# A change to a kernel

A Trainium2 kernel in raw Bass. Each change is traced through the code before it is run; then its result is given, and at the end why.

## The inputs

From the reference program:

~~~python
kernel_name = 'mk_gnn_resnorm_d2_gnn_r32_d7b6f4'
~~~

The reference program's inputs, by name, type and shape:

~~~text
x: float32 [3125, 64]
src: int32 [100000]
dst: int32 [100000]
edge_attr_16: float32 [100000, 16]
L0_gnn_W_att: float32 [64, 16]
L0_gnn_W_i: float32 [64, 64]
L0_gnn_b_i: float32 [64]
L0_gnn_W_j: float32 [64, 64]
L0_gnn_b_j: float32 [64]
L0_gnn_W_v: float32 [64, 64]
L0_gnn_b_v: float32 [64]
L0_gnn_res_dense_W: float32 [3, 64, 64]
L0_gnn_res_dense_b: float32 [3, 64]
L0_gnn_res_res_W: float32 [3, 64, 64]
L0_gnn_res_res_b: float32 [3, 64]
L0_gnn_gate: float32 [64]
L1_gnn_l1_wq: float32 [64, 128]
L1_gnn_l1_bq: float32 [128]
L1_gnn_l1_wk: float32 [64, 128]
L1_gnn_l1_bk: float32 [128]
L1_gnn_l1_wv: float32 [64, 128]
L1_gnn_l1_bv: float32 [128]
L1_gnn_l1_ws: float32 [64, 64]
L1_gnn_l1_bs: float32 [64]
L1_gnn_l2_wq: float32 [64, 128]
L1_gnn_l2_bq: float32 [128]
L1_gnn_l2_wk: float32 [64, 128]
L1_gnn_l2_bk: float32 [128]
L1_gnn_l2_wv: float32 [64, 128]
L1_gnn_l2_bv: float32 [128]
L1_gnn_l2_ws: float32 [64, 64]
L1_gnn_l2_bs: float32 [64]
~~~

## The kernel

This version passes the check below. Parts that the changes do not touch are left out, as marked.

~~~python
from contextlib import ExitStack
import concourse.bass as bass
from concourse import mybir
N = 3125
E = 100000
F = 64
R = 16
P = 125
NT = N // P
G = 8
EP = 128
EJ = -(-E // (EP * 2 * G)) * 2 * G
NG = EJ // G
SHORT = E // EP
LONGS = E - EP * SHORT
TAILG = SHORT // G
assert SHORT + 1 <= EJ and TAILG == NG - 1 and LONGS % 16 == 0
HALF = (NT + 1) // 2
HC = HALF * P
LC = HC // 5
CH = 7
LOADS = 2 * 7 + 2
BLK = 4
MW = 112
D = BLK * MW
ND = CH * D
ON = ND // MW
QN = 5
QUINTS = NT // QN
SLOTS = 28
CBUFS = 3
LEAD = 3
PART = 16
PP = PART + LEAD
LAST = 2 * CH - 1
JOIN = CH
JLEAD = -11
JPP = 21
JPART = 5
EARLY = 14
INVERT = 11
BANKS = 6
EMPTY = 2.0 ** -60
STEEP = 6e28
GAP_SCALE = 4.09
GAP_BIAS = -97.2
POOLED = [k for k in range(1, CH * NT // 5) if k % 5 in (0, 2, 4)]
STEEPED = [k for k in range(CH * NT // 5) if k not in POOLED]
assert SLOTS == NT + LEAD and EARLY + 7 == JPP == NT - 4 and NT + JLEAD == EARLY
assert ND >= N and D <= 512 and MW <= P
FILLS = 50
EARLY_FILLS = 8
FIRST_FILLS = 3
ROUND = 4
FILL = -(-(N * ND + ROUND * EP) // (128 * FILLS))
FETCHED = (G // 2 - 1, G - 1)
NF = len(FETCHED)
KB = 112
HI = 5
LO = N // HI
LOW = LO + 7
PIECES = 3
VHI = HI - 1
BEHIND = 4
EARLIER = 2 * ROUND * EP
SPLIT = P // 16 * 16
BIG = 1e30
FLOOR = -1e20
HEADS = 2
EXP_LN_SET = 6
ATT = CH * NT
def build(nc, x, src, dst, edge_attr, W_att, W_i, b_i, W_j, b_j, W_v, b_v, rd_W, rd_b, rr_W, rr_b, gate,
          wq1, bq1, wk1, bk1, wv1, bv1, ws1, bs1, wq2, bq2, wk2, bk2, wv2, bv2, ws2, bs2, out):
    f32 = mybir.dt.float32
    f16 = mybir.dt.float16
    bf16 = mybir.dt.bfloat16
    i32 = mybir.dt.int32
    ALU = mybir.AluOpType
    ACT = mybir.ActivationFunctionType
    AX = mybir.AxisListType.X
    layers = [(wq1, bq1, wk1, bk1, wv1, bv1, ws1, bs1), (wq2, bq2, wk2, bk2, wv2, bv2, ws2, bs2)]
    xj_dram = nc.dram_tensor("xj_rows", [N, F], f32, kind="Internal").ap()
    cnt_dram = nc.dram_tensor("edge_counts", [128 * FILLS * FILL, 1], f32, kind="Internal").ap()
    key_dram = nc.dram_tensor("tile_keys", [EJ, EP], f32, kind="Internal").ap()
    target_dram = nc.dram_tensor("fetch_targets", [NG, NF * 5 * EP], f16, kind="Internal").ap()
    cnt_fills = cnt_dram.rearrange("(p a b) o -> p a (b o)", p=128, a=FILLS)
    cnt_rows = cnt_dram[0:N * ND, :].rearrange("(t p d) o -> p t (d o)", p=P, t=NT)
    ctx = ExitStack()
    with ctx:
        ctx.enter_context(nc.allow_non_contiguous_dma(reason="short bias columns"))
        def sb(name, cols, dt=f32):
            return ctx.enter_context(nc.sbuf_tensor(name, [128, cols], dt))
        sems = {}
        def sem(name):
            if name not in sems:
                sems[name] = ctx.enter_context(nc.semaphore(name))
            return sems[name]
        T = sb("scores", SLOTS * HEADS * D)
        XH = sb("nodes_and_gaps", QN * D + ON * F)
        X1t, Ht = XH[:, 0:QN * D], XH[:, QN * D:QN * D + ON * F]
        SKt = sb("dense_weights", 9 * 128)
        hTt = sb("h_features", ND)
        qTt = sb("q_features", ND)
        kTt = sb("k_features", ND)
        Vt = sb("v_nodes", NT * HEADS * F)
        Rt = sb("running_max", HEADS * D)
        MBt = sb("max_of_targets", HEADS * D)
        CL = sb("counts_and_logs", CBUFS * QN * D)
        WL = sb("layer_weights", 128 + 128 + 128 + 64)
        BR = sb("bias_rows", 2 * 128 + 64)
        BC = sb("bias_columns", 19)
        ident = sb("identity", 128)
        small = sb("small", 224)
        halfc = sb("half_column", 1)
        PS = ctx.enter_context(nc.psum_tensor("PS", [128, 8, 512], f32))
        def grid(t, a, off=0, b=None, parts=128):
            return t[0:parts, off:off + a * b].rearrange("p (a b) -> p a b", b=b)
        X = CL[0:P, 2000:2000 + (NT + 1) * F].rearrange("p (j h f) -> p j h f", h=2, f=F)
        X1 = X1t[0:P, 0:NT * F].rearrange("p (t f) -> p t f", f=F)
        H = Ht[0:P, 0:NT * F].rearrange("p (t f) -> p t f", f=F)
        BD = grid(SKt, 9, 0, 128)
        BDraw = grid(T, 9, 0, 128)
        xT2 = CL[:, 4600:4600 + HC]
        M = kTt[:, 0:HC]
        Z = qTt[:, 0:HC]
        LG = Vt[:, 0:HC]
        XA = hTt[:, 0:HC]
        XJ = T[:, 1200:1200 + HC]
        XJn = grid(T, NT + 1, 3000, F, P)
        cfill = CL[:, 0:FILL]
        at = [5000]
        def take(n):
            at[0] += n
            return at[0] - n
        def taken(n):
            o = take(n)
            return T[:, o:o + n]
        def taken16(n, dt):
            return taken((n + 1) // 2).bitcast(dt)
        gx = [X1t[:, u * G * F:(u + 1) * G * F] for u in range(2)]
        f8 = [taken(G * R), taken(G * R)]
        fT = taken(EP)
        Wblk = taken(G * F)
        low = hTt[:, HC:HC + (2 * ROUND - 1) * EP]
        low_pairs = taken((2 * ROUND - 1) * EP // 2)
        lowh = PS[:, 5, :].bitcast(bf16)[:, 0:(2 * ROUND - 1) * EP]
        ranked = taken16(2 * ROUND * EP, bf16).rearrange("p (s c) -> p s c", s=2)
        target_oh = taken16(NF * 5 * EP, bf16).rearrange("p (c e) -> p c e", c=NF * 5)[0:P]
        target_rows = [t[0:P, 0:NF * 5 * EP // 2].bitcast(f16) for t in (Rt, MBt)]
        target_cut = taken16(NF * 5 * EP, f16).rearrange("p (f c e) -> p f c e", f=NF, c=5)[0:NG]
        target_hi = Vt[:, HC:HC + NF * NG]
        target_lo = Vt[:, HC + NF * NG:HC + 2 * NF * NG]
        hi_matches = Vt[:, HC + 2 * NF * NG:HC + (2 + HI) * NF * NG]
        key_rows = [taken(G * EP) for _ in range(2)]
        key_turned = grid(Rt, EJ // KB, 0, EP, KB)
        o = take(R)
        Watt = T[0:F, o:o + R]
        o = take(F)
        WattT = T[0:R, o:o + F]
        iota_i = taken(LOW).bitcast(i32)
        iota_h = taken16(LOW, f16)
# ... lines 162 to 176 left out
        def col(n):
            sc[0] += n
            assert sc[0] <= 192
            return small[:, sc[0] - n:sc[0]]
# ... lines 181 to 191 left out
        rest = XJ[0:P, 0:NT * F].rearrange("p (h c f) -> p c h f", h=HI, c=5)
        rows_f32 = XJn[:, 0:NT, :].rearrange("p (h c) f -> p c h f", c=5)
        third = PIECES * HI * F // 2
        table = [t[0:P, HC + third * j:HC + third * j + third].bitcast(bf16).rearrange("p (i h f) -> p i h f", i=PIECES, h=HI)
                 for t, n in ((qTt, 3), (kTt, 2)) for j in range(n)]
        rows_out = PS[:, 7, EP:EP + HI * F]
        keys_at = [PS[0:KB, 5 + j // 4, (j % 4) * EP:(j % 4 + 1) * EP] for j in range(EJ // KB)]
        targets_at = [PS[0:NG, 7, (f + 1) * EP:(f + 2) * EP] for f in range(NF)]
        both_targets = PS[0:NG, 7, EP:(NF + 1) * EP].rearrange("p (f e) -> p f e", f=NF)
        sums = [PS[0:P, b, 0:HI * F].rearrange("p (h f) -> p h f", h=HI) for b in range(HI)]
        AGG = X
        Ts = T[0:P, :].rearrange("p (s h d) -> p s h d", s=SLOTS, h=HEADS)
        RM, MB = (t[0:P, :].rearrange("p (h d) -> p h d", h=HEADS) for t in (Rt, MBt))
        RP = PS[0:P, 6:8, 0:D]
        C5 = [CL[0:P, r * QN * D:(r + 1) * QN * D].rearrange("p (t d) -> p t d", t=QN) for r in range(CBUFS)]
        qT, kT = qTt[:, :], kTt[:, :]
        V = Vt[0:P, :].rearrange("p (t h c) -> p t h c", t=NT, h=HEADS)
        mrow = small[0:MW, 192:192 + BLK * HEADS]
        G5 = [XH[0:P, r * QN * D // 2:(r + 1) * QN * D // 2].bitcast(bf16).rearrange("p (t d) -> p t d", t=QN) for r in range(2)]
        DN, AOn = SKt[:, 0:D], SKt[:, D:2 * D]
        o = 2 * D
        head_of = SKt[:, o:o + 128]
        halves = SKt[:, o + 128:o + 192]
        ones = SKt[0:P, o + 192:o + 224]
        O = Ht[0:MW, :].rearrange("p (t f) -> p t f", t=ON)
        lnsum, lnvar = T[0:P, 9000:9000 + NT], T[0:P, 9100:9100 + NT]
        lnsq = grid(T, NT, 10000, F, P)
        osum, ovar = T[0:MW, 9000:9000 + ON], T[0:MW, 9100:9100 + ON]
        osq = grid(T, ON, 10000, F, MW)
        def rows_of(l):
            return slice(F * l, F * l + F)
        def wq_(l):
            return WL[rows_of(l), 0:128]
        def wk_(l):
            return WL[rows_of(l), 128:256]
        def wv_(l):
            return WL[rows_of(l), 256:384]
        def ws_(l):
            return WL[rows_of(l), 384:448]
        skip_and_ws = WL[:, 384:448]
        def h_(l, a, n):
            return hTt[rows_of(l), a:a + n]
        def by_vector(g, i):
            return g == LAST and i % QN in (1, 3, 4)
        shifts = {}
        for v in range(2):
            n = 0
            for g in range(2 * CH):
                for i in range(NT):
                    n += by_vector(g, i) == v
                    if by_vector(g, i) == v:
                        shifts[g, i] = n
        pairs = [PS[:, 0:3, 0:500], PS[:, 3:4, 0:P]]
        block_at = [PS[:, j // 4, (j % 4) * P:(j % 4 + 1) * P] for j in range(HALF)]
        node_at = [PS[0:P, j // 4, (j % 4) * 128:(j % 4 + 1) * 128] for j in range(HALF)]
        score_slot = [PS[0:P, 2 * r:2 * r + 2, 0:D] for r in range(2)]
        part_bank = 2 * (PP % 2)
        assert PP % 2 == JPP % 2 == 1 and JPP * P + P > (CH - 1) * D >= JPP * P
        def pause_of(g):
            return JPP if g == JOIN else PP
        def slot_of(g, i):
            return (i + (i >= pause_of(g))) % 2
        def projects(g):
            return g - 2 if g >= 2 and g not in (JOIN, JOIN + 1) else None
        AO, DEN = PS[:, 4, 0:D], PS[:, 5, 0:D]
        lin5 = PS[:, 0:5, 0:LC]
        def qk_bank(n):
            return PS[:, n % BANKS, 0:D]
        def product(stage, a):
            return PS[:, (5 * stage + a) % 8, 0:LC]
        def cols(v, a):
            return v[:, a * LC:(a + 1) * LC]
        def five(v):
            return v.rearrange("p (a b) -> p a b", a=5)
        def edge_parts(a):
            cut = LONGS * (SHORT + 1)
            return [(slice(0, LONGS), SHORT + 1, a[0:cut]), (slice(LONGS, EP), SHORT, a[cut:E])]
        def load_features(eng, g, u):
            for q, width, rows in edge_parts(edge_attr):
                v = rows.rearrange("(p j) r -> p (j r)", p=q.stop - q.start)
                n = G * R
                if isinstance(g, int) and g == TAILG:
                    n = (width - g * G) * R
                eng.dma_start(f8[u][q, 0:n], v[:, bass.ds(g * (G * R), n)]).then_inc(sem(f"f_loaded{u}"), 16)
        def load_keys(eng, g, u):
            eng.dma_start(key_rows[u].rearrange("p (o c) -> p o c", o=1),
                          key_dram.rearrange("(g s) e -> g (s e)", s=G)[bass.ds(g, 1), :].unsqueeze(0).to_broadcast([EP, 1, G * EP])
                          ).then_inc(sem(f"keys_loaded{u}"), 16)
        def load_targets(eng, g, u):
            eng.dma_start(target_rows[u].rearrange("p (o c) -> p o c", o=1),
                          target_dram[bass.ds(g, 1), :].unsqueeze(0).to_broadcast([P, 1, NF * 5 * EP])).then_inc(sem(f"targets_loaded{u}"), 16)
        def load_weights(eng, h):
            eng.wait_ge(sem("bd_zeroed"), 1)
            q = slice(64 * h, 64 * h + 64)
            for i, w in enumerate((W_i, W_j, W_v)):
                eng.dma_start(BDraw[q, i, q], w).then_inc(sem("weights_loaded"), 16)
            for i, w in ((3, rd_W), (6, rr_W)):
                eng.dma_start(BDraw[q, i:i + 3, q], w.rearrange("k g f -> g k f")).then_inc(sem("weights_loaded"), 16)
            for i, b in enumerate((b_i, b_j, b_v, gate)):
                eng.dma_start(BC[q, i:i + 1], b.rearrange("(f o) -> f o", o=1)).then_inc(sem("weights_loaded"), 16)
            for i, b in ((4, rd_b), (7, rr_b)):
                eng.dma_start(BC[q, i:i + 3], b.rearrange("k f -> f k")).then_inc(sem("weights_loaded"), 16)
        block = ctx.enter_context(nc.Block())
        @block.sync
        def _(sp):
            xv = x.rearrange("(t p) f -> p t f", p=P)
            for q in (slice(0, SPLIT), slice(SPLIT, P)):
                sp.dma_start(X[q, :, 0, :], xv[q, 0:HALF, :]).then_inc(sem("x_loaded"), 16)
                sp.dma_start(X[q, 0:NT - HALF, 1, :], xv[q, HALF:NT, :]).then_inc(sem("x_loaded"), 16)
            load_weights(sp, 0)
            sp.wait_ge(sem("edges_padded"), 2)
            for a, dest in ((src, src_i), (dst, dst_i)):
                for q, width, keys in edge_parts(a):
                    sp.dma_start(dest[q, 0:width], keys.rearrange("(p j) -> p j", p=q.stop - q.start)
                                 ).then_inc(sem("edges_loaded"), 16)
            sp.dma_start(Watt, W_att).then_inc(sem("watt_loaded"), 16)
            for u in range(2):
                load_features(sp, u, u)
            sp.wait_ge(sem("fills_set"), 1)
            for a in range(FILLS):
                if a == FIRST_FILLS:
                    sp.wait_ge(sem("wblk_zeroed"), 1)
                    sp.wait_ge(sem("wattT_copied"), 1)
                    for j in range(G):
                        sp.dma_start(Wblk[R * j:R * j + R, F * j:F * j + F], WattT).then_inc(sem("wblk_ready"), 16)
                    sp.wait_ge(sem("keys_out"), 2)
                    sp.dma_start(key_dram.rearrange("(j p) e -> p j e", p=KB), key_turned).then_inc(sem("rows_stored"), 16)
                    sp.wait_ge(sem("targets_cut"), 5)
                    sp.dma_start(target_dram.rearrange("g (c e) -> g c e", e=EP), target_cut.rearrange("p f c e -> p (f c) e")).then_inc(sem("rows_stored"), 16)
                    sp.wait_ge(sem("rows_stored"), 32)
                    for u in range(2):
                        load_keys(sp, u, u)
                        load_targets(sp, u, u)
                if a == EARLY_FILLS:
                    sp.wait_ge(sem("xj_stored"), 32)
                sp.dma_start(cnt_fills[:, a, :], cfill).then_inc(sem("counts_cleared"), 16)
            for l, (wq, bq, wk, bk, wv, bv, ws, bs) in enumerate(layers):
                for w, dest in ((wq, wq_(l)), (wk, wk_(l)), (wv, wv_(l)), (ws, ws_(l))):
                    sp.dma_start(dest, w).then_inc(sem("layer_weights"), 16)
                for b, i in ((bq, 12 + l), (bk, 14 + l)):
                    sp.dma_start(BC[:, i:i + 1], b.rearrange("(f o) -> f o", o=1)).then_inc(sem("layer_weights"), 16)
                sp.dma_start(BR[:, 128 * l:128 * l + 128], bv.rearrange("(o f) -> o f", o=1).to_broadcast([128, 128])).then_inc(sem("layer_weights"), 16)
            sp.dma_start(BC[F:128, 16:17], layers[0][7].rearrange("(f o) -> f o", o=1)).then_inc(sem("layer_weights"), 16)
            sp.dma_start(BR[:, 256:320], layers[1][7].rearrange("(o f) -> o f", o=1).to_broadcast([128, F])).then_inc(sem("layer_weights"), 16)
            sp.wait_ge(sem("count_added"), 16 * EJ)
            def load(k):
                c, g = k // QUINTS % CH, k % QUINTS
                if k == CBUFS - 1:
                    sp.wait_ge(sem("y_ready"), 5)
                if CBUFS <= k < CH * QUINTS + CBUFS:
                    sp.wait_ge(sem("gaps_stored"), 32 * (k - CBUFS + 1))
                if k >= CBUFS:
                    sp.wait_ge(sem("scored"), QN * (k - CBUFS + 1))
                for q in (slice(0, SPLIT), slice(SPLIT, P)):
                    sp.dma_start(C5[k % CBUFS][q], cnt_rows[q, g * QN:(g + 1) * QN, c * D:(c + 1) * D]).then_inc(sem(f"count_loaded{k % CBUFS}"), 16)
            def store(k):
                c, g = k // QUINTS, k % QUINTS
                if k in POOLED:
                    sp.wait_ge(sem("gap_taken"), POOLED.index(k) + 1)
                else:
                    sp.wait_ge(sem("steepened"), STEEPED.index(k) + 1)
                for q in (slice(0, SPLIT), slice(SPLIT, P)):
                    sp.dma_start(cnt_rows[q, g * QN:(g + 1) * QN, c * D:(c + 1) * D], C5[k % CBUFS][q]).then_inc(sem("gaps_stored"), 16)
            sp.wait_ge(sem("sum_blocks"), 1)
            for k in range(2 * CH * QUINTS):
                load(k)
                if CBUFS - 1 <= k < CH * QUINTS + CBUFS - 1:
                    store(k - CBUFS + 1)
            sp.wait_ge(sem("result_ready"), 1)
            full = N // MW
            sp.dma_start(out[0:full * MW, :].rearrange("(t p) f -> p t f", p=MW), O[:, 0:full, :]).then_inc(sem("stored"), 16)
            sp.dma_start(out[full * MW:N, :], O[0:N - full * MW, full, :]).then_inc(sem("stored"), 16)
            sp.wait_ge(sem("stored"), 32)
        @block.gpsimd
        def _(pool):
            nc.gpsimd.memset(BDraw, 0.0).then_inc(sem("bd_zeroed"), 1)
            nc.gpsimd.iota(src_i[:, SHORT:EJ], pattern=[[0, EJ - SHORT]], base=N, channel_multiplier=0).then_inc(sem("edges_padded"), 1)
            nc.gpsimd.memset(T[:, dst_o + SHORT:dst_o + EJ], 0.0).then_inc(sem("edges_padded"), 1)
            nc.gpsimd.memset(ident[:, :], 0.0).then_inc(sem("ident_zeroed"), 1)
            pool.wait_ge(sem("ident_zeroed"), 1)
            nc.gpsimd.affine_select(out=ident[:, :], in_=ident[:, :], compare_op=ALU.not_equal, fill=1.0, base=0,
                                    pattern=[[-1, 128]], channel_multiplier=1).then_inc(sem("ident_ready"), 1)
            nc.gpsimd.memset(Wblk, 0.0).then_inc(sem("wblk_zeroed"), 1)
            nc.gpsimd.memset(cfill, EMPTY).then_inc(sem("fills_set"), 1)
            nc.gpsimd.iota(iota_i, pattern=[[1, LOW]], base=0, channel_multiplier=0).then_inc(sem("iota_set"), 1)
            nc.gpsimd.memset(low, float(EARLIER)).then_inc(sem("low_set"), 1)
            pool.wait_ge(sem("low_set"), 1)
            nc.gpsimd.affine_select(out=low, in_=low, compare_op=ALU.is_gt, fill=1.0, base=(ROUND - 1) * EP,
                                    pattern=[[-1, (2 * ROUND - 1) * EP]], channel_multiplier=1).then_inc(sem("low_ready"), 1)
            nc.gpsimd.iota(trash_i, pattern=[[EP, ROUND]], base=N * ND, channel_multiplier=1).then_inc(sem("trash_iota"), 1)
            nc.gpsimd.iota(lane_i, pattern=[[0, 1]], base=0, channel_multiplier=1).then_inc(sem("lanes_set"), 1)
            def settled():
                pool.sem_inc(sem("pool_waited"), 1)
            def gather(g, u, s):
                pool.indirect_dma_start(gx[u][:, s * F:(s + 1) * F], None, xj_dram,
                                        bass.IndirectOffsetOnAxis(ap=dcur[u][:, s:s + 1], axis=0)
                                        ).then_inc(sem(f"gathered{u}"), 16)
            def scatter(h, s, index, value):
                if s % ROUND == 0:
                    pool.wait_ge(sem("count_added"), 16 * G * h + 16 * s)
                    settled()
                pool.indirect_dma_start(cnt_dram, bass.IndirectOffsetOnAxis(ap=index[:, s:s + 1], axis=0),
                                        value[:, s:s + 1], None, compute_op=ALU.add
                                        ).then_inc(sem("count_added"), 16)
            def group(g, u, scatters):
                pool.wait_ge(sem("targets_staged"), g + 1)
                if scatters:
                    pool.wait_ge(sem("counts_staged"), 2 * (g - BEHIND) + 2)
                settled()
                for s in range(0, G, ROUND):
                    if scatters:
                        for e in range(ROUND):
                            scatter(g - BEHIND, s + e, cidx[u], cnt[u])
                    for e in range(ROUND):
                        if s + e not in FETCHED:
                            gather(g, u, s + e)
            pool.wait_ge(sem("xj_stored"), 32)
            for g in range(BEHIND):
                group(g, g % 2, False)
            pool.wait_ge(sem("counts_cleared"), 16 * FILLS)
            with pool.Fori(BEHIND // 2, NG // 2) as k:
                for u in range(2):
                    group(2 * k + u, u, True)
            pool.wait_ge(sem("indexed"), 2 * NG)
            for h in range(NG - BEHIND, NG):
                for s in range(G):
                    scatter(h, s, cidx_all[:, h * G:(h + 1) * G], cnt_all[:, h * G:(h + 1) * G])
            def normalize(g):
                pool.wait_ge(sem("sums_out"), 2 * (g + 1))
                pool.wait_ge(sem("sums_inverted"), 2 * (g + 1))
                nc.gpsimd.tensor_tensor(AOn, AOn, DN, ALU.mult).then_inc(sem("normalized"), 1)
            def take_gap(k):
                if k in POOLED:
                    pool.wait_ge(sem("gaps_ready"), POOLED.index(k) + 1)
                    nc.gpsimd.tensor_tensor(C5[k % CBUFS], C5[k % CBUFS], G5[POOLED.index(k) % 2], ALU.subtract).then_inc(sem("gap_taken"), 1)
            take_gap(2)
            take_gap(4)
            take_gap(5)
            for g in range(2 * CH):
                pool.wait_ge(sem("max_spread"), g + 1)
                for i in range(NT):
                    k = QUINTS * (g + 1) + i // QN
                    if i in (QN, 3 * QN) and k < CH * QUINTS:
                        pool.wait_ge(sem("steepened"), STEEPED.index(k) + 1)
                    if i == 10:
                        take_gap(QUINTS * (g + 1) + 2)
                    if i == 19:
                        take_gap(QUINTS * (g + 1) + 4)
                    if not by_vector(g, i):
                        t = Ts[:, (g * NT + i) % SLOTS]
                        nc.gpsimd.tensor_tensor(t, t, MB, ALU.subtract).then_inc(sem("shifted"), 1)
                    if g == JOIN - 1 and i == 2 or projects(g + 1) is not None and i == INVERT + 3:
                        normalize(g - 1)
                take_gap(QUINTS * (g + 2))
                if g == JOIN - 1:
                    normalize(g)
                    for b in range(7):
                        n = min(4, NT - 4 * b)
                        pool.wait_ge(sem("v_copied"), 7 + b + 1)
                        v = V[:, 4 * b:4 * b + n].rearrange("p t h c -> p t (h c)")
                        nc.gpsimd.tensor_tensor(v, v, BR[0:P, 128:256].unsqueeze(1).to_broadcast([P, n, 128]), ALU.add).then_inc(sem("v_biased"), 1)
            normalize(LAST)
        @block.scalar
        def _(act):
            ssp_n, lin_n = [0], [0]
            def load_exp_ln():
                act.add_instruction(mybir.InstLoadActFuncSet(name=nc.get_next_instruction_name(), engine=mybir.EngineType.Activation, act_func_set_id=EXP_LN_SET, ins=[], outs=[]))
            load_exp_ln()
            load_weights(act, 1)
            def ssp(z):
                k = ssp_n[0]
                ssp_n[0] += 1
                act.wait_ge(sem("ssp_done"), k)
                nc.scalar.activation(LG, z, ACT.Abs).then_inc(sem("ssp_abs"), 1)
                act.wait_ge(sem("ssp_abs"), k + 1)
                nc.scalar.activation(LG, LG, ACT.Exp, scale=-1.0).then_inc(sem("ssp_exp"), 1)
                act.wait_ge(sem("ssp_exp"), k + 1)
                nc.scalar.activation(LG, LG, ACT.Ln, scale=0.5, bias=halfc[:, :]).then_inc(sem("ssp_ln"), 1)
            def lin_bias(b):
                lin_n[0] += 1
                act.wait_ge(sem("lin_done"), lin_n[0])
                act.wait_ge(sem("ssp_done"), ssp_n[0])
                nc.scalar.activation(five(Z), lin5, ACT.Identity, bias=BC[:, b:b + 1]).then_inc(sem("lin_used"), 1)
                act.wait_ge(sem("lin_used"), lin_n[0])
            act.wait_ge(sem("x_blocks"), 1)
            nc.scalar.activation(xT2[:, 0:1500].rearrange("p (a b) -> p a b", a=3), pairs[0], ACT.Copy).then_inc(sem("xT_copied"), 1)
            nc.scalar.activation(xT2[:, 1500:HC].rearrange("p (a b) -> p a b", a=1), pairs[1], ACT.Copy).then_inc(sem("xT_copied"), 1)
            act.wait_ge(sem("xT_copied"), 2)
            act.wait_ge(sem("half_set"), 1)
            ssp(xT2)
            act.wait_ge(sem("bd_in_psum"), 1)
            nc.scalar.activation(BD[:, 0:8, :].rearrange("p (a b) c -> p a (b c)", a=2), PS[:, 4:6, :], ACT.Copy).then_inc(sem("bd_ready"), 1)
            nc.scalar.activation(BD[:, 8, :], PS[:, 6, 0:128], ACT.Copy).then_inc(sem("bd_ready"), 1)
            act.wait_ge(sem("watt_in_psum"), 1)
            nc.scalar.activation(WattT, PS[0:R, 7, 0:F], ACT.Copy).then_inc(sem("wattT_copied"), 1)
            lin_bias(1)
            ssp(Z)
            act.wait_ge(sem("xj_in_psum"), 1)
            for h in range(2):
                nc.scalar.activation(XJn[:, HALF * h:HALF * h + 12, :].rearrange("p (a b) f -> p a b f", a=3),
                                     PS[0:P, 0:3, :].rearrange("p a (b h f) -> p a b h f", h=2, f=F)[:, :, :, h, :],
                                     ACT.Copy).then_inc(sem("xj_part"), 1)
                nc.scalar.activation(XJn[:, HALF * h + 12, :], PS[0:P, 3, F * h:F * h + F], ACT.Copy).then_inc(sem("xj_part"), 1)
            act.wait_ge(sem("xj_part"), 4)
            for q in (slice(0, SPLIT), slice(SPLIT, P)):
                act.dma_start(xj_dram.rearrange("(t p) f -> p t f", p=P)[q], XJn[q, 0:NT, :]).then_inc(sem("xj_stored"), 16)
            def copy_fT(g):
                act.wait_ge(sem("fT_in_psum"), g + 1)
                act.wait_ge(sem("g_in_psum"), g)
                nc.scalar.activation(fT, PS[:, 7, 0:EP], ACT.Copy).then_inc(sem("fT_copied"), 1)
            copy_fT(0)
            for c in range(5):
                nc.scalar.activation(table[c][:, 0], rows_f32[:, c], ACT.Copy).then_inc(sem("table_first"), 1)
            act.wait_ge(sem("table_rest"), 5)
            for c in range(5):
                nc.scalar.activation(table[c][:, 1], rest[:, c], ACT.Copy).then_inc(sem("table_second"), 1)
            lin_bias(0)
            ssp(Z)
            def edge_group(g, last):
                act.wait_ge(sem("messages"), g + 1)
                nc.scalar.activation(pieces[:, 0, :], msg, ACT.Copy).then_inc(sem("piece1"), 1)
                act.wait_ge(sem("left1"), g + 1)
                nc.scalar.activation(pieces[:, 1, :], left, ACT.Copy).then_inc(sem("piece2"), 1)
                act.wait_ge(sem("piece3"), g + 1)
                for s in range(G):
                    if s == 2 and not last:
                        copy_fT(g + 1)
                    if not isinstance(g, int) or g:
                        act.wait_ge(sem("tile_summed"), G * (g - 1) + s + 1)
                    nc.scalar.activation(last_fifth[:, s], pieces[:, :, s * F:(s + 1) * F], ACT.Copy, scale=hi_is[:, VHI, s:s + 1]
                                         ).then_inc(sem("last_fifth_spread"), 1)
            def load_edges(g, u):
                act.wait_ge(sem("matched"), G * (g - 1))
                load_keys(act, g, u)
                act.wait_ge(sem("target_matched"), NF * (g - 1))
                load_targets(act, g, u)
            load_features(act, 2, 0)
            for u in range(2):
                edge_group(u, False)
                load_edges(u + 2, u)
                load_features(act, u + 3, 1 - u)
            with act.Fori(1, NG // 2 - 2) as k:
                for u in range(2):
                    edge_group(2 * k + u, False)
                    load_edges(2 * k + u + 2, u)
                    load_features(act, 2 * k + u + 3, 1 - u)
            for u in range(4):
                edge_group(NG - 4 + u, u == 3)
                if u < 2:
                    load_edges(NG - 2 + u, u)
                if u == 0:
                    load_features(act, NG - 1, 1)
            for k in range(4):
                for a in range(5):
                    n = 5 * k + a
                    if k < 3:
                        act.wait_ge(sem("block_biased"), n + 1)
                        nc.scalar.activation(cols(LG, a), cols(Z, a), ACT.Abs).then_inc(sem("block_abs"), 1)
                    else:
                        act.wait_ge(sem("residual_added"), 10 + a + 1)
                        nc.scalar.activation(cols(LG, a), cols(M, a), ACT.Abs).then_inc(sem("block_abs"), 1)
                    act.wait_ge(sem("block_abs"), n + 1)
                    nc.scalar.activation(cols(LG, a), cols(LG, a), ACT.Exp, scale=-1.0).then_inc(sem("block_exp"), 1)
                    act.wait_ge(sem("block_exp"), n + 1)
                    nc.scalar.activation(cols(LG, a), cols(LG, a), ACT.Ln, scale=0.5, bias=halfc[:, :]).then_inc(sem("block_ln"), 1)
            act.wait_ge(sem("y_in_psum"), 1)
            for h in range(2):
                nc.scalar.activation(H[:, HALF * h:HALF * h + 12, :].rearrange("p (a b) f -> p a b f", a=3),
                                     PS[0:P, 0:3, :].rearrange("p a (b h f) -> p a b h f", h=2, f=F)[:, :, :, h, :],
                                     ACT.Copy).then_inc(sem("y_nodes"), 1)
            nc.scalar.activation(H[:, 12, :], PS[0:P, 3, 0:F], ACT.Copy).then_inc(sem("y_nodes"), 1)
            def ln_act(k, rows, squares, var):
                act.wait_ge(sem("ln_centered"), k + 1)
                nc.scalar.activation(squares, rows, ACT.Square).then_inc(sem("ln_squared"), 1)
                act.wait_ge(sem("ln_var"), k + 1)
                nc.scalar.activation(var, var, ACT.Sqrt).then_inc(sem("ln_std"), 1)
            ln_act(0, H, lnsq, lnvar)
            load_exp_ln()
            for b in range(7):
                n = min(4, NT - 4 * b)
                act.wait_ge(sem("h_block"), b + 1)
                nc.scalar.activation(hTt[0:F, 4 * b * P:(4 * b + n) * P], PS[0:F, b, 0:n * P], ACT.Copy
                                     ).then_inc(sem("hT_copied"), 1)
            def logs(k):
                act.wait_ge(sem(f"count_loaded{k % CBUFS}"), 32 * (k // CBUFS + 1))
                nc.scalar.activation(C5[k % CBUFS], C5[k % CBUFS], ACT.Ln, scale=2.0).then_inc(sem("logged"), 1)
            def gaps(k):
                act.wait_ge(sem("logged"), k + 1)
                p = POOLED.index(k)
                if p >= 2:
                    act.wait_ge(sem("gap_taken"), p - 1)
                nc.scalar.activation(G5[p % 2], C5[k % CBUFS], ACT.Exp, scale=-GAP_SCALE, bias=BC[0:P, 17:18]).then_inc(sem("gaps_ready"), 1)
            act.wait_ge(sem("sum_bias_set"), 2)
            def copy_q(l, c, bank):
                act.wait_ge(sem("qk_in_psum"), 2 * (CH * l + c) + 2)
                nc.scalar.activation(qT[:, c * D:(c + 1) * D], bank, ACT.Identity, scale=0.125, bias=BC[:, 12 + l:13 + l]
                                     ).then_inc(sem("q_copied"), 1)
            def copy_v(b):
                n = min(4, NT - 4 * b)
                act.wait_ge(sem("v_in_psum"), 7 + b + 1)
                nc.scalar.activation(V[:, 4 * b:4 * b + n].rearrange("p t h c -> p t (h c)"),
                                     PS[0:P, 4 + b % 2, 0:n * 128].rearrange("p (t c) -> p t c", t=n), ACT.Copy).then_inc(sem("v_copied"), 1)
            def spread(g):
                act.wait_ge(sem("max_in_psum"), g + 1)
                nc.scalar.activation(MB, PS[0:P, 6:8, 0:D], ACT.Copy).then_inc(sem("max_spread"), 1)
            def exps(g, i):
                act.wait_ge(sem("shifted_by_vector" if by_vector(g, i) else "shifted"), shifts[g, i])
                t = Ts[:, (g * NT + i) % SLOTS]
                nc.scalar.activation(t, t, ACT.Exp).then_inc(sem("weighed"), 1)
            def copy_sums(g):
                act.wait_ge(sem("weighted_sums"), (g + 1) * NT)
                act.wait_ge(sem("projected"), g)
                nc.scalar.activation(DN, DEN, ACT.Identity, bias=BC[:, 18:19]).then_inc(sem("sums_out"), 1)
                nc.scalar.activation(AOn, AO, ACT.Copy).then_inc(sem("sums_out"), 1)
            def copy_spread(g):
                act.wait_ge(sem("sums_spread"), g + 1)
                nc.scalar.activation(DN, DEN, ACT.Copy).then_inc(sem("spread_copied"), 1)
            def next_h(c):
                act.wait_ge(sem("projected"), c + 1)
                nc.scalar.activation(h_(1, c * D, D), PS[F:128, part_bank, 0:D], ACT.Identity, bias=BC[F:128, 16:17]).then_inc(sem("attended"), 1)
            def begin_max(g):
                act.wait_ge(sem("scored"), g * NT + 1)
                act.wait_ge(sem("max_spread"), g)
                nc.scalar.activation(RP, Ts[:, g * NT % SLOTS], ACT.Copy).then_inc(sem("max_begun"), 1)
# ... lines 616 to 664 left out
        def _(dve):
            ssp_n, lin_n = [0], [0]
            def ssp(z, dest):
                ssp_n[0] += 1
                dve.wait_ge(sem("ssp_ln"), ssp_n[0])
                nc.vector.scalar_tensor_tensor(dest, z, 0.0, LG, ALU.max, ALU.add).then_inc(sem("ssp_done"), 1)
            chain = [0]
            def link(ins):
                chain[0] += 1
                ins.then_inc(sem("vector_chain"), 1)
                dve.wait_ge(sem("vector_chain"), chain[0])
# ... lines 676 to 687 left out
            def prepare_keys():
                dve.wait_ge(sem("edges_loaded"), 64)
                nc.vector.tensor_copy(dstf_all, dst_i).then_inc(sem("vector_chain"), 1)
                chain[0] += 1
                link(nc.vector.tensor_copy(srcf_all, src_i))
                nc.vector.scalar_tensor_tensor(key_all, srcf_all, float(ND), dstf_all, ALU.mult, ALU.add).then_inc(sem("keys_ready"), 1)
            def split_targets():
                targets = dstf_all[:, FETCHED[0]:EJ:G // NF]
                link(nc.vector.tensor_scalar(target_hi, targets, float(LO), None, ALU.is_ge))
                for k in range(2, HI + 1):
                    link(nc.vector.scalar_tensor_tensor(target_hi, targets, float(k * LO), target_hi, ALU.is_ge, ALU.add))
                nc.vector.scalar_tensor_tensor(target_lo, target_hi, float(-LO), targets, ALU.mult, ALU.add).then_inc(sem("targets_split"), 1)
            def turn_out_keys():
                dve.wait_ge(sem("keys_turned"), 1)
                nc.vector.tensor_copy(key_turned[:, 0:4], PS[0:KB, 5, :].rearrange("p (j e) -> p j e", j=4)).then_inc(sem("keys_out"), 1)
                nc.vector.tensor_copy(key_turned[:, 4:7], PS[0:KB, 6, 0:3 * EP].rearrange("p (j e) -> p j e", j=3)).then_inc(sem("keys_out"), 1)
                dve.wait_ge(sem("targets_turned"), 1)
                for c in range(5):
                    nc.vector.tensor_scalar(target_cut[:, :, c, :], both_targets, float(-P * c), None, ALU.add).then_inc(sem("targets_cut"), 1)
            def prepare_edges():
                link(nc.vector.tensor_scalar(hi_all, srcf_all, float(LO), None, ALU.is_ge))
# ... lines 709 to 717 left out
            def stage_targets(g, u):
                nc.vector.tensor_copy(dcur[u], dst_i[:, bass.ds(g * G, G)]).then_inc(sem("targets_staged"), 1)
            def stage_counts(h, u, first):
                if not first:
                    dve.wait_ge(sem("count_added"), 16 * G * (h - 1))
                nc.vector.tensor_copy(cidx[u], cidx_all[:, bass.ds(h * G, G)]).then_inc(sem("counts_staged"), 1)
                nc.vector.tensor_copy(cnt[u], cnt_all[:, bass.ds(h * G, G)]).then_inc(sem("counts_staged"), 1)
            def stage_keys(g):
                nc.vector.tensor_copy(keyc, key_all[:, bass.ds(g * G, G)]).then_inc(sem("key_columns"), 1)
            def match(g, s, u):
                r, e = s // ROUND, s % ROUND
                if not isinstance(g, int) or G * g + s > 1:
                    dve.wait_ge(sem("matched"), G * g + s - 1)
                nc.vector.scalar_tensor_tensor(ranked[:, s % 2, :], key_rows[u][:, r * ROUND * EP:(r + 1) * ROUND * EP], keyc[:, s:s + 1],
                                               lowh[:, EP * (ROUND - 1 - e):EP * (2 * ROUND - 1 - e)], ALU.is_equal, ALU.mult,
                                               accum_out=weight[:, s:s + 1]).then_inc(sem("matched"), 1)
            def await_keys(g, u, k):
                dve.wait_ge(sem("key_columns"), g + 1)
                dve.wait_ge(sem(f"keys_loaded{u}"), 16 * (k + 1))
            def index_counts(g):
                sl = bass.ds(g * G, G)
                dve.wait_ge(sem("matched"), G * (g + 1))
                nc.vector.tensor_copy(cnt_all[:, sl], weight).then_inc(sem("indexed"), 1)
                nc.vector.scalar_tensor_tensor(moved, weight, float(EARLIER), trash_all[:, sl], ALU.is_ge, ALU.mult).then_inc(sem("moved"), 1)
                dve.wait_ge(sem("moved"), g + 1)
                nc.vector.scalar_tensor_tensor(cidx_all[:, sl], key_all[:, sl], 0.0, moved, ALU.add, ALU.add).then_inc(sem("indexed"), 1)
            def match_target(g, f, u, k):
                dve.wait_ge(sem(f"targets_loaded{u}"), 16 * (k + 1))
                if not isinstance(g, int) or g:
                    dve.wait_ge(sem("rows_in_psum"), NF * g)
                nc.vector.tensor_scalar(target_oh[:, 5 * f:5 * f + 5, :].rearrange("p c e -> p (c e)"),
                                        target_rows[u][:, f * 5 * EP:(f + 1) * 5 * EP], lane[0:P], None, ALU.is_equal
                                        ).then_inc(sem("target_matched"), 1)
            def stage_his(g):
                if not isinstance(g, int) or g:
                    dve.wait_ge(sem("rows_taken"), NF * HI * g)
                nc.vector.tensor_copy(hi_now, hi_matches[:, bass.ds(g * (NF * HI), NF * HI)]).then_inc(sem("hi_staged"), 1)
# ... lines 755 to 766 left out
            def match_low(g, s, first):
                if not first:
                    dve.wait_ge(sem("tile_summed"), G * (g - 1) + s + 1)
                nc.vector.tensor_scalar(onehot[:, s, :], iota_h, los[:, s:s + 1], None, ALU.is_equal).then_inc(sem("low_matched"), 1)
# ... lines 771 to 828 left out
            dve.wait_ge(sem("table_first"), 5)
# ... lines 830 to 840 left out
            dve.wait_ge(sem("bd_ready"), 2)
            dve.wait_ge(sem("keys_out"), 2)
            nc.vector.tensor_copy(PS[:, 5, 0:(2 * ROUND - 1) * EP // 2], low_pairs).then_inc(sem("low_in_psum"), 1)
            dve.wait_ge(sem("low_in_psum"), 1)
# ... lines 845 to 853 left out
            def edge_group(g, u, k, first=False, counts=None, last=False, end=False):
                if not end:
                    stage_keys(g + 1)
                compute(g, u, k, first, counts, last, end)
# ... lines 858 to 925 left out
            for h in range(HEADS):
                q = slice(F * h, F * h + F)
                nc.vector.tensor_scalar(halves[q, :], ident[q, q], 0.5, None, ALU.mult).then_inc(sem("patterns_set"), 1)
            nc.vector.memset(ones, 1.0).then_inc(sem("patterns_set"), 1)
            def copy_k(l, c, bank):
                dve.wait_ge(sem("qk_in_psum"), 2 * (CH * l + c) + 1)
                nc.vector.tensor_scalar(kT[:, c * D:(c + 1) * D], bank, BC[:, 14 + l:15 + l], None, ALU.add).then_inc(sem("k_copied"), 1)
# ... lines 933 to 941 left out
            def steepen(k):
                dve.wait_ge(sem("logged"), k + 1)
                nc.vector.scalar_tensor_tensor(C5[k % CBUFS], C5[k % CBUFS], STEEP, C5[k % CBUFS], ALU.mult, ALU.min).then_inc(sem("steepened"), 1)
# ... lines 945 to 958 left out
            def running(g, i):
                n = g * NT + i
                dve.wait_ge(sem("scored"), n + 1)
                if i > 1:
                    dve.wait_ge(sem("max_run"), g * (NT - 1) + i - 1)
                if i == 1:
                    dve.wait_ge(sem("max_begun"), g + 1)
                nc.vector.tensor_tensor(RM if i == NT - 1 else RP, RP, Ts[:, n % SLOTS], ALU.max
                                        ).then_inc(sem("max_run"), 1)
            def column_max(g):
                dve.wait_ge(sem("max_moved"), g + 1)
                nc.vector.tensor_reduce(mrow.rearrange("p (h b) -> p h b", h=HEADS),
                                        PS[0:MW, 6:8, 0:BLK * P].rearrange("p h (b c) -> p h b c", b=BLK), AX, ALU.max
                                        ).then_inc(sem("max_reduced"), 1)
                dve.wait_ge(sem("max_reduced"), g + 1)
                nc.vector.tensor_scalar(mrow, mrow, FLOOR, None, ALU.max).then_inc(sem("max_ready"), 1)
            def shift(g, i):
                dve.wait_ge(sem("max_spread"), g + 1)
                t = Ts[:, (g * NT + i) % SLOTS]
                nc.vector.tensor_tensor(t, t, MB, ALU.subtract).then_inc(sem("shifted_by_vector"), 1)
            def invert(g, part):
                dve.wait_ge(sem("spread_copied"), g + 1)
                q = DN[:, part * D // 2:(part + 1) * D // 2]
                nc.vector.reciprocal(q, q).then_inc(sem("sums_inverted"), 1)
            def outputs(c):
                dve.wait_ge(sem("projected"), CH + c + 1)
                nc.vector.tensor_tensor(O[:, BLK * c:BLK * c + BLK, :], PS[0:MW, part_bank, 0:BLK * F].rearrange("p (t f) -> p t f", t=BLK),
                                        BR[0:MW, 256:320].unsqueeze(1).to_broadcast([MW, BLK, F]), ALU.add).then_inc(sem("attended"), 1)
            def score_and_run(g, i):
                score(g, i)
                if i >= 2:
                    running(g, i - 1)
                if i == NT - 1:
                    running(g, i)
                    column_max(g)
# ... lines 994 to 1029 left out
        def _(pe):
            lin_n = [0]
            def lin(w, v):
                pe.wait_ge(sem("lin_used"), lin_n[0])
                lin_n[0] += 1
                for a in range(5):
                    ins = nc.tensor.matmul(PS[:, a, 0:LC], BD[:, w, :], v[:, a * LC:(a + 1) * LC], start=True, stop=True)
                ins.then_inc(sem("lin_done"), 1)
# ... lines 1038 to 1040 left out
            def to_features(a, name):
                for j in range(HALF):
                    ins = nc.tensor.transpose(block_at[j], a[:, j, :, :].rearrange("p h f -> p (h f)"), ident[0:P, 0:P])
                ins.then_inc(sem(name), 1)
            def to_nodes(a, name):
                for j in range(HALF):
                    ins = nc.tensor.transpose(node_at[j], a[:, j * P:(j + 1) * P], ident[:, :])
                ins.then_inc(sem(name), 1)
# ... lines 1049 to 1052 left out
            ins.then_inc(sem("bd_in_psum"), 1)
            pe.wait_ge(sem("watt_loaded"), 16)
            nc.tensor.transpose(PS[0:R, 7, 0:F], Watt, ident[0:F, 0:F]).then_inc(sem("watt_in_psum"), 1)
            pe.wait_ge(sem("bd_ready"), 2)
            pe.wait_ge(sem("ssp_done"), 1)
            lin(1, XA)
            pe.wait_ge(sem("keys_ready"), 1)
            for j in range(EJ // KB):
                ins = nc.tensor.transpose(keys_at[j], key_all[:, j * KB:(j + 1) * KB], ident[:, :])
            ins.then_inc(sem("keys_turned"), 1)
            pe.wait_ge(sem("wattT_copied"), 1)
            pe.wait_ge(sem("targets_split"), 1)
            for f in range(NF):
# ... lines 1066 to 1069 left out
            def turn_features(g, u, k):
                pe.wait_ge(sem(f"f_loaded{u}"), 32 * (k + 1))
                pe.wait_ge(sem("fT_copied"), g)
                pe.wait_ge(sem("rows_taken"), NF * HI * g)
                nc.tensor.transpose(PS[:, 7, 0:EP], f8[u], ident[:, :]).then_inc(sem("fT_in_psum"), 1)
            def filters(g):
                pe.wait_ge(sem("fT_copied"), g + 1)
                pe.wait_ge(sem("messages"), g)
                nc.tensor.matmul(PS[:, 6, :], fT, Wblk, start=True, stop=True).then_inc(sem("g_in_psum"), 1)
            def fetch_rows(g, f):
                pe.wait_ge(sem("target_matched"), NF * g + f + 1)
# ... lines 1081 to 1096 left out
            def edge_group(g, u, k, first, last):
                for s in range(G):
                    sum_tile(g, s, first)
                    if last:
                        continue
                    if s == 0:
                        turn_features(g + 1, 1 - u, k + u)
                    if s in (1, 3):
                        fetch_rows(g + 1, s // 2)
                    if s == 4:
                        filters(g + 1)
            pe.wait_ge(sem("targets_cut"), 5)
            turn_features(0, 0, 0)
            pe.wait_ge(sem("xj_part"), 4)
            lin(0, XA)
            pe.wait_ge(sem("wblk_ready"), 16 * G)
            pe.wait_ge(sem("keys_out"), 2)
            filters(0)
            pe.wait_ge(sem("table_third"), 5)
# ... lines 1116 to 1165 left out
            def next_qk(c, r):
                pe.wait_ge(sem("attended"), c + 1)
                for j, w in enumerate((wk_(1), wq_(1))):
                    nc.tensor.matmul(PS[:, 2 * r + j, 0:D], w, h_(1, c * D, D), start=True, stop=True).then_inc(sem("qk_in_psum"), 1)
            def next_v(b):
                if b >= 2:
                    pe.wait_ge(sem("v_copied"), 7 + b - 1)
                for t in range(4 * b, min(4 * b + 4, NT)):
                    to = PS[0:P, 4 + b % 2, t % 4 * 128:(t % 4 + 1) * 128]
                    ins = nc.tensor.matmul(to, h_(1, t * P, P), wv_(1), start=True, stop=True)
                ins.then_inc(sem("v_in_psum"), 1)
            def scores(g, i):
# ... lines 1178 to 1184 left out
                for h in range(HEADS):
                    q = slice(F * h, F * h + F)
                    ins = nc.tensor.matmul(score_slot[slot_of(g, i)][:, h, :], kT[q, i * P:(i + 1) * P], qT[q, c * D:(c + 1) * D], start=True, stop=True)
                ins.then_inc(sem("scores_in_psum"), 1)
            def move_max(g):
                pe.wait_ge(sem("max_run"), (g + 1) * (NT - 1))
                for q in range(BLK * HEADS):
                    ins = nc.tensor.transpose(PS[0:MW, 6 + q // BLK, q % BLK * P:(q % BLK + 1) * P], Rt[0:P, q * MW:(q + 1) * MW], ident[0:P, 0:P])
                ins.then_inc(sem("max_moved"), 1)
            def spread_max(g):
                pe.wait_ge(sem("max_ready"), g + 1)
                for q in range(BLK * HEADS):
                    ins = nc.tensor.matmul(PS[0:P, 6 + q // BLK, q % BLK * MW:(q % BLK + 1) * MW], mrow[:, q:q + 1].to_broadcast([MW, P]),
                                           ident[0:MW, 0:MW], start=True, stop=True)
                ins.then_inc(sem("max_in_psum"), 1)
# ... lines 1200 to 1217 left out
            def spread_sums(g):
                pe.wait_ge(sem("sums_out"), 2 * g + 1)
                nc.tensor.matmul(DEN, head_of, DN, start=True, stop=True).then_inc(sem("sums_spread"), 1)
# ... lines 1221 to 1303 left out
_INS = ['x', 'src', 'dst', 'edge_attr_16', 'L0_gnn_W_att', 'L0_gnn_W_i', 'L0_gnn_b_i', 'L0_gnn_W_j', 'L0_gnn_b_j', 'L0_gnn_W_v', 'L0_gnn_b_v', 'L0_gnn_res_dense_W', 'L0_gnn_res_dense_b', 'L0_gnn_res_res_W', 'L0_gnn_res_res_b', 'L0_gnn_gate', 'L1_gnn_l1_wq', 'L1_gnn_l1_bq', 'L1_gnn_l1_wk', 'L1_gnn_l1_bk', 'L1_gnn_l1_wv', 'L1_gnn_l1_bv', 'L1_gnn_l1_ws', 'L1_gnn_l1_bs', 'L1_gnn_l2_wq', 'L1_gnn_l2_bq', 'L1_gnn_l2_wk', 'L1_gnn_l2_bk', 'L1_gnn_l2_wv', 'L1_gnn_l2_bv', 'L1_gnn_l2_ws', 'L1_gnn_l2_bs']
_OUTS = [((3125, 64), 'float32')]
def kernel(**inputs):
# ... lines 1307 to 1312 left out
    for name in _INS:
        a = _np.ascontiguousarray(inputs[name])
        arrays[f"in_{name}_dram"] = a
        args.append(nc.dram_tensor(f"in_{name}_dram", a.shape, _mybir.dt.from_np(a.dtype), kind="ExternalInput").ap())
    for i, (shape, dtype) in enumerate(_OUTS):
        dt = _mybir.dt.from_np(_np.dtype(dtype))
        args.append(nc.dram_tensor(f"out_{i}_dram", shape, dt, kind="ExternalOutput").ap())
# ... lines 1320 to 1323 left out
~~~

## The check

Each version is built for the chip and then run in the instruction-level simulator with its race detector on. The run must end, and the outputs must be finite and agree with the reference within bounds. A version can fail by a data race, a semaphore race, a deadlock, NaN or inf, wrong values, a read of memory that it has not written, or a refusal by the build. The simulator fills memory that was never written with NaN and refuses most reads of bytes that still belong to an earlier tile. The race detector takes semaphore waits and drains, with what follows from them, as order. Queue order serves between TensorE's matmuls and transposes, except in the row-tile case below; on another engine it does not order a compute instruction's write after an earlier compute instruction's read, whatever the distance. It also counts as data races, when nothing orders them, two engines on one PSUM bank and 32-partition quadrant, reads included; two matmuls from different row tiles of one tiling mode into one bank and quadrant; and two Pool instructions in which different Q7 cores both read or both write the same 16 partitions, the cores being counted from each operand's start partition. A wait on an engine's compute instruction covers its earlier compute instructions. Most reads of SBUF or PSUM bytes last written under another tensor's name are refused, padding included.

## Change 1, to the kernel above

~~~diff
--- before.py
+++ after.py
@@ -49,8 +49,9 @@
 assert SLOTS == NT + LEAD and EARLY + 7 == JPP == NT - 4 and NT + JLEAD == EARLY
 assert ND >= N and D <= 512 and MW <= P
 FILLS = 50
+FIRST_FILLS = 3
+SECOND_FILLS = 5
 EARLY_FILLS = 8
-FIRST_FILLS = 3
 ROUND = 4
 FILL = -(-(N * ND + ROUND * EP) // (128 * FILLS))
 FETCHED = (G // 2 - 1, G - 1)
@@ -294,37 +295,45 @@
         block = ctx.enter_context(nc.Block())
         @block.sync
         def _(sp):
+            def clear(a):
+                sp.dma_start(cnt_fills[:, a, :], cfill).then_inc(sem("counts_cleared"), 16)
             xv = x.rearrange("(t p) f -> p t f", p=P)
             for q in (slice(0, SPLIT), slice(SPLIT, P)):
                 sp.dma_start(X[q, :, 0, :], xv[q, 0:HALF, :]).then_inc(sem("x_loaded"), 16)
                 sp.dma_start(X[q, 0:NT - HALF, 1, :], xv[q, HALF:NT, :]).then_inc(sem("x_loaded"), 16)
             load_weights(sp, 0)
+            sp.dma_start(Watt, W_att).then_inc(sem("watt_loaded"), 16)
+            sp.wait_ge(sem("fills_set"), 1)
+            for a in range(FIRST_FILLS):
+                clear(a)
             sp.wait_ge(sem("edges_padded"), 2)
             for a, dest in ((src, src_i), (dst, dst_i)):
                 for q, width, keys in edge_parts(a):
                     sp.dma_start(dest[q, 0:width], keys.rearrange("(p j) -> p j", p=q.stop - q.start)
                                  ).then_inc(sem("edges_loaded"), 16)
-            sp.dma_start(Watt, W_att).then_inc(sem("watt_loaded"), 16)
             for u in range(2):
                 load_features(sp, u, u)
-            sp.wait_ge(sem("fills_set"), 1)
-            for a in range(FILLS):
-                if a == FIRST_FILLS:
-                    sp.wait_ge(sem("wblk_zeroed"), 1)
-                    sp.wait_ge(sem("wattT_copied"), 1)
-                    for j in range(G):
-                        sp.dma_start(Wblk[R * j:R * j + R, F * j:F * j + F], WattT).then_inc(sem("wblk_ready"), 16)
-                    sp.wait_ge(sem("keys_out"), 2)
-                    sp.dma_start(key_dram.rearrange("(j p) e -> p j e", p=KB), key_turned).then_inc(sem("rows_stored"), 16)
-                    sp.wait_ge(sem("targets_cut"), 5)
-                    sp.dma_start(target_dram.rearrange("g (c e) -> g c e", e=EP), target_cut.rearrange("p f c e -> p (f c) e")).then_inc(sem("rows_stored"), 16)
-                    sp.wait_ge(sem("rows_stored"), 32)
-                    for u in range(2):
-                        load_keys(sp, u, u)
-                        load_targets(sp, u, u)
-                if a == EARLY_FILLS:
-                    sp.wait_ge(sem("xj_stored"), 32)
-                sp.dma_start(cnt_fills[:, a, :], cfill).then_inc(sem("counts_cleared"), 16)
+            for a in range(FIRST_FILLS, SECOND_FILLS):
+                clear(a)
+            sp.wait_ge(sem("wblk_zeroed"), 1)
+            sp.wait_ge(sem("wattT_copied"), 1)
+            for j in range(G):
+                sp.dma_start(Wblk[R * j:R * j + R, F * j:F * j + F], WattT).then_inc(sem("wblk_ready"), 16)
+            sp.wait_ge(sem("keys_out"), 2)
+            sp.dma_start(key_dram.rearrange("(j p) e -> p j e", p=KB), key_turned).then_inc(sem("rows_stored"), 16)
+            sp.wait_ge(sem("targets_cut"), 5)
+            sp.dma_start(target_dram.rearrange("g (c e) -> g c e", e=EP), target_cut.rearrange("p f c e -> p (f c) e")).then_inc(sem("rows_stored"), 16)
+            for a in range(SECOND_FILLS, EARLY_FILLS):
+                clear(a)
+            sp.wait_ge(sem("xj_part"), 4)
+            for q in (slice(0, SPLIT), slice(SPLIT, P)):
+                sp.dma_start(xj_dram.rearrange("(t p) f -> p t f", p=P)[q], XJn[q, 0:NT, :]).then_inc(sem("xj_stored"), 16)
+            sp.wait_ge(sem("rows_stored"), 32)
+            for u in range(2):
+                load_keys(sp, u, u)
+                load_targets(sp, u, u)
+            for a in range(EARLY_FILLS, FILLS):
+                clear(a)
             for l, (wq, bq, wk, bk, wv, bv, ws, bs) in enumerate(layers):
                 for w, dest in ((wq, wq_(l)), (wk, wk_(l)), (wv, wv_(l)), (ws, ws_(l))):
                     sp.dma_start(dest, w).then_inc(sem("layer_weights"), 16)
@@ -493,8 +502,6 @@
                                      ACT.Copy).then_inc(sem("xj_part"), 1)
                 nc.scalar.activation(XJn[:, HALF * h + 12, :], PS[0:P, 3, F * h:F * h + F], ACT.Copy).then_inc(sem("xj_part"), 1)
             act.wait_ge(sem("xj_part"), 4)
-            for q in (slice(0, SPLIT), slice(SPLIT, P)):
-                act.dma_start(xj_dram.rearrange("(t p) f -> p t f", p=P)[q], XJn[q, 0:NT, :]).then_inc(sem("xj_stored"), 16)
             def copy_fT(g):
                 act.wait_ge(sem("fT_in_psum"), g + 1)
                 act.wait_ge(sem("g_in_psum"), g)
~~~

### Trace

**Step 1. The diff in order.**
- Constants: `SECOND_FILLS = 5` is new; `FIRST_FILLS` moves.
- SP: a helper `clear(a)` holds the old fill DMA (reads `cfill`, writes `cnt_fills[:, a, :]`, adds 16 to `counts_cleared`).
- SP: the `Watt` load moves ahead of the edge loads. The `fills_set` wait and fills 0..2 also move ahead of them.
- SP: fills 3..4 follow the feature loads; the waits and DMAs for `Wblk`, `key_dram` and `target_dram` follow those.
- SP: fills 5..7 come next, then a new wait on `xj_part` and the two `xj_dram` stores, then `rows_stored` 32, the loads of keys and targets, and fills 8..49.
- SP: the wait on `xj_stored` 32 is gone.
- ACT: the two `xj_dram` stores are removed; the `xj_part` wait stays.

**Step 2. Fill count.** The ranges are 0..2, 3..4, 5..7 and 8..49, which is 3 + 2 + 3 + 42 = 50. `counts_cleared` reaches 800, and Pool waits for `16 * FILLS` = 800 before the first scatter. Each index occurs once, so no DRAM stripe is missed.

**Step 3. Is `cfill` written before the earlier fills read it?** FILL is ceil(9800512 / 6400) = 1532, so `cfill` is columns 0..1531 of `CL`. Pool writes it with `memset(cfill, EMPTY).then_inc(sem("fills_set"), 1)`, and SP runs `wait_ge(sem("fills_set"), 1)` before `clear(0)`. `X` starts at column 2000 and `xT2` at 4600, so neither meets it. The next printed users of those columns are the `C5` loads, and SP issues them after `count_added` 16 * EJ. Pool scattered only after `counts_cleared` 800, so all fill reads are finished by then.

**Step 4. Can `fills_set` hang SP ahead of the edge loads?** Pool's path to that memset is BDraw, the two pads, `ident` with a wait on its own `ident_zeroed`, and Wblk. It waits on nothing from SP, so the earlier wait always ends.

**Step 5. Edge loads and `Watt`.** The edge loads still stand behind `wait_ge(sem("edges_padded"), 2)`, so the column at SHORT is padded before the long rows overwrite it. `Watt` no longer stands behind that wait. Its bytes are `T[0:F, o:o + R]` from `take(R)`, above column 5000. The early Pool writes are BDraw at columns 0..1151, the pads of the edge arrays, `Wblk` and `iota_i` (other `take`s) and separate tensors. Lines 162 to 176 are left out, so the exact place of `src_i` is unseen; the allocator only advances in what is printed. PE still waits for `watt_loaded` 16.

**Step 6. Is `XJn` finished when SP stores it?** ACT makes four writes, each adding 1 to `xj_part`: two for h = 0 (tiles 0..11 and 12) and two for h = 1 (13..24 and 25). SP waits for `xj_part` 4, the sum of all four. The view `XJn[q, 0:NT, :]` covers tiles 0..24 on partitions 0..111 and 112..124. The stores are SBUF to DRAM with plain fp32 on both sides, legal for the SP queue, and `XJn` is defined in the enclosing function.

**Step 7. Is `xj_dram` complete before the gathers?** Each store adds 16 to `xj_stored`, and Pool waits for 32 before `group(0, ...)`. The Trainium skill's DMA page says a partial count proves nothing while the full count proves that the data landed; 32 is the full sum of both.

**Step 8. Does the removed SP wait on `xj_stored` order anything else?** After it came fills 8..49 and the layer weights. The fills touch `cnt_dram` and `cfill`, not `xj_dram`. The layer weights go to `WL`, `BR` and `BC` columns 12..16, while the first weight loads fill `BC` columns 0..9. None of these are XJ bytes. The wait held traffic back but guarded no printed pair of accesses.

**Step 9. Could `XJn` be overwritten while the SP store reads it?** `XJn` is T columns 3000..4663. `rest` is T columns 1200..2799, and the `table` pieces lie in `qTt` and `kTt`. The later printed overwriter is the score slots `Ts`, in the attention phase. Pool passes `xj_stored` 32 before any gather or scatter, SP passes `count_added` 16 * EJ before the first count load, and ACT's `logs` waits for those loads. The `score` body is left out; order for its first write rests on the message phase, which needs the gathers that follow `xj_stored`. ACT's `rows_f32` copies are reads too.

**Step 10. Is there a new cycle?** `xj_stored` now needs SP to pass `wattT_copied`, `keys_out` 2, `targets_cut` 5 and `xj_part` 4.
- `wattT_copied`: ACT needs `watt_in_psum`, from a PE transpose after `watt_loaded` and `bd_in_psum`. All the loads are already issued.
- `keys_out`: DVE after `keys_turned`, PE after `keys_ready`, DVE after `edges_loaded` 64. Edge loads precede the waits on SP.
- `targets_cut`: DVE after `targets_turned`; PE's printed waits there are `wattT_copied` and `targets_split`.
- `xj_part`: ACT after `lin_done`, the second `ssp` and `xj_in_psum`.

None of the printed waits on these paths names `xj_stored`, `gathered`, `keys_loaded0` or `wblk_ready`. PE itself waits for `targets_cut` 5 before `turn_features(0, 0, 0)`, so targets precede the edge work by design. `wblk_ready` is waited for after `lin(0, XA)`, later than `xj_part` 4 on PE. DVE lines 771 to 828 and PE lines 1066 to 1069 are unseen, but a back edge would need a hidden wait on something issued only after these SP waits, such as gathered rows. ACT no longer owes SP a DMA, which removes an edge.

**Step 11. `Rt` reuse.** `key_turned` and `target_rows[0]` are both in `Rt`. The key store reads it, then SP waits for `rows_stored` 32 before `load_targets(sp, 0, 0)` writes it. The xj stores slipped between do not touch `Rt`, and the sum 32 still needs both row stores.

**Step 12. Semaphores shared by two queues.** `f_loaded0` gets SP's 32, then ACT's `load_features(act, 2, 0)` comes after `copy_fT(0)`, which follows PE's wait for 32. For `f_loaded1`, ACT's first load comes after `copy_fT(1)`, which needs PE's wait for 32 on that buffer. `keys_loaded` from ACT follows `matched` 8, itself behind the SP load. `xj_stored` now has only SP increments and a wait on the total.

**Step 13. Forecast.** The riskiest access is the SP read of `XJn`, closed by `sp.wait_ge(sem("xj_part"), 4)` ahead and Pool's `xj_stored` 32 behind. The remaining doubt is a hidden wait that turns Step 10 into a cycle. The change should pass.

Verdict before the run: it passes the check (chance of passing: 91 in 100).

### Result

The version passed the check. It also gave the right result on a Trainium2 chip.

## Why change 1 passed

A near version failed with a data race:

~~~text
RaceCondition: Single-core race (core 0)
READ(scores) without proper synchronization with prior op WRITE(scores) which is Activation instruction #24, but this READ is only synchronized with Activation instructions through #23.
Prior Instruction I-1366 : ACT Activation wait:S[xj_in_psum]>=1 out=[dt.float32@scores_set+3000:[[25088, 125], [1, 768]]] in=[dt.float32@PS_set:[[4096, 125], [128, 12], [1, 64]], 0, 1, 0] func=ActivationFunctionType.Copy  update:S[xj_part]++1
[cut]
~~~

From that version to this one:

~~~diff
--- before.py
+++ after.py
@@ -502,4 +502,5 @@
                                      ACT.Copy).then_inc(sem("xj_part"), 1)
                 nc.scalar.activation(XJn[:, HALF * h + 12, :], PS[0:P, 3, F * h:F * h + F], ACT.Copy).then_inc(sem("xj_part"), 1)
+            act.wait_ge(sem("xj_part"), 4)
             def copy_fT(g):
                 act.wait_ge(sem("fT_in_psum"), g + 1)
~~~

The move took the `xj_dram` stores off ACT, and the wait in front of them could have looked like theirs alone. ACT also needs it. Four activations write `XJn`, and soon after ACT reads those bytes again through `rows_f32` in the `table[c][:, 0]` copies. `act.wait_ge(sem("xj_part"), 4)` stands between them and was kept.

The near version differs only by lacking that line. Its message names the write: I-1366, output at scores+3000, 768 columns, which is the first h = 0 copy of 12 tiles of 64. The reader is cut off. It is likely the first table copy. `copy_fT(0)` does not help: PE issues `turn_features(0, 0, 0)` before its own `xj_part` wait, so `fT_in_psum` carries no order for those writes. The SP stores have their own `xj_part` 4 wait, and DVE's printed wait on `table_first` would cover earlier ACT work.

The rule comes from the message together with the stated check: an ACT read needs a semaphore wait or an explicit drain behind an earlier ACT write of the same bytes. The Trainium skill's VectorE page likewise reports stale same-engine reads on the chip, with a ScalarE accumulator case. The near version's effect on a chip was not run.

The trace in hindsight. The forecast was right. Step 6 decided the moved stores: four `xj_part` increments, and SP waits for 4; Step 7 closed the gathers with 32. The gap is in Steps 9 and 13. Step 9 passes over ACT's own `rows_f32` copies as reads and asks only about overwriting; it never asks whether they see ACT's four writes. Step 13 names SP's read as the riskiest, while the near run failed where only ACT's wait was missing. Step 1 records that this wait stays but no step says what it serves. Steps 5, 9 and 10 leaned on left-out lines; the pass settles their doubts about overlap, late overwriting and a hidden cycle for the simulator, and the chip run gave the right result.

To carry over. When a DMA is moved to another queue, check whether the wait in front of it on the old engine also orders that engine's own later reads of the same bytes, and keep it if so.
